# A change to a kernel

A Trainium2 kernel in raw Bass. Each change is traced through the code before it is run; then its result is given, and at the end why.

## The inputs

From the reference program:

~~~python
kernel_name = 'mk_lm_tower_d4_tok_ids512_r4_46eee4'
~~~

The reference program's inputs, by name, type and shape:

~~~text
x: int32 [2, 1024]
L0_tok_feature_table: float32 [121, 37]
L0_tok_special_embed: float32 [4, 128]
L0_tok_W1: float32 [37, 64]
L0_tok_b1: float32 [64]
L0_tok_W2: float32 [64, 128]
L0_tok_b2: float32 [128]
L0_attn_Wq: float32 [128, 128]
L0_attn_bq: float32 [128]
L0_attn_Wk: float32 [128, 128]
L0_attn_bk: float32 [128]
L0_attn_Wv: float32 [128, 128]
L0_attn_bv: float32 [128]
L0_ffn_fc1_w: float32 [512, 128]
L0_ffn_fc1_b: float32 [512]
L0_ffn_fc2_w: float32 [64, 512]
L0_ffn_fc2_b: float32 [64]
L1_attn_w_attn: float32 [128, 1544]
L1_attn_w_proj: float32 [512, 128]
L1_ffn_ln_g: float32 [128]
L1_ffn_ln_b: float32 [128]
L1_ffn_w_r: float32 [8, 128]
L1_ffn_b_r: float32 [8]
L1_ffn_W1: float32 [8, 128, 512]
L1_ffn_b1: float32 [8, 512]
L1_ffn_W2: float32 [8, 512, 128]
L1_ffn_b2: float32 [8, 128]
L2_attn_w_qkv: float32 [384, 128]
L2_attn_w_proj: float32 [128, 128]
L2_attn_b_proj: float32 [128]
L2_ffn_pos_w: float32 [128, 1, 3]
L2_ffn_pos_b: float32 [128]
L2_ffn_qkv_w: float32 [384, 128]
L2_ffn_qkv_b: float32 [384]
L2_ffn_wo_w: float32 [128, 128]
L2_ffn_wo_b: float32 [128]
L3_attn_Lambda_re: float32 [64]
L3_attn_Lambda_im: float32 [64]
L3_attn_B: float32 [64, 128, 2]
L3_attn_C: float32 [128, 64, 2]
L3_attn_D: float32 [128]
L3_attn_log_step: float32 [64]
L3_ffn_gate_w: float32 [128, 16]
L3_ffn_gate_b: float32 [16]
L3_ffn_shared_w1: float32 [128, 192]
L3_ffn_shared_b1: float32 [192]
L3_ffn_shared_w2: float32 [96, 128]
L3_ffn_shared_b2: float32 [128]
L3_ffn_shared_act: float32 [5]
L3_ffn_expert_w1: float32 [16, 128, 192]
L3_ffn_expert_b1: float32 [16, 192]
L3_ffn_expert_w2: float32 [16, 96, 128]
L3_ffn_expert_b2: float32 [16, 128]
L3_ffn_expert_act: float32 [16, 5]
~~~

## The kernel

This version passes the check below. Parts that the changes do not touch are left out, as marked.

~~~python
from contextlib import ExitStack
import numpy as np
import concourse.bass as bass
from concourse import mybir
F32 = mybir.dt.float32
I32 = mybir.dt.int32
ACT = mybir.ActivationFunctionType
ALU = mybir.AluOpType
AX = mybir.AxisListType
P = 128
D = 128
B = 2
S = 1024
N = B * S
TILES = N // P
CH = S // P
BF16 = mybir.dt.bfloat16
VOC = 121
EPS = 1e-5
BANK = 512
# ... lines 21 to 23 left out
    def sem(name):
        m.signals.append(nc.alloc_semaphore(prefix + name))
        return m.signals[-1]
# ... lines 27 to 69 left out
SCORE_UNITS = 10
SCORES = [("near", 0, 0), ("near", 1, 0), ("mid", 1, 0), ("near", 2, 0), ("far", 2, 0), ("far", 2, 1),
# ... lines 72 to 76 left out
def layernorm(nc, m, name, src, dst, dstT, gain=None, shift=None, loaded=None, fetch=None, pad=None):
    with ExitStack() as ctx:
        stats = ctx.enter_context(nc.sbuf_tensor(f"{name}_stats", [P, TILES, 6], F32))
        small = ctx.enter_context(nc.sbuf_tensor(f"{name}_small", [P, 8, TILES], F32))
        ps = ctx.enter_context(nc.psum_tensor(f"{name}_ps", [P, 4, BANK], F32))
        sem = signals(nc, m, f"{name}_")
        chain, var_ready, rstd_ready, normed, turned = (sem(x) for x in ("chain", "var_ready", "rstd_ready", "normed", "turned"))
        mean, rstd = small[:, 0, :], small[:, 1, :]
# ... lines 85 to 88 left out
        def _(dve):
            for k, of in enumerate(halves):
# ... lines 91 to 94 left out
                diff, sumsq, var = small[:, 2, of], small[:, 3, of], small[:, 4, of]
# ... lines 96 to 141 left out
def stage_l0_tables(nc, m, w):
    with ExitStack() as ctx:
        def sb(name, shape, dt=F32):
            return ctx.enter_context(nc.sbuf_tensor(f"l0_{name}", shape, dt))
        sem = signals(nc, m, "l0_")
# ... lines 147 to 159 left out
        stats, small = sb("stats", [VOC, 3, 6]), sb("small", [VOC, 5, 3])
        mean, rstd, diff, sumsq, var = (small[:, i, :] for i in range(5))
        ps_a, ps_e, ps_q, ps_k, ps_v, ps_s, ps_f, ps_t = (
# ... lines 163 to 179 left out
        cleared, filled, onehot_in, var_ready, rstd_ready, x_ready = (
            sem(x) for x in ("cleared", "filled", "onehot_in", "var_ready", "rstd_ready", "x_ready"))
# ... lines 182 to 218 left out
        def _(pe):
# ... lines 220 to 267 left out
            pe.matmul(ps_s[:, :], m.interp, m.fc1T[:, :, :].rearrange("p c d -> p (c d)"), start=True, stop=True).then_inc(w1f_ready, 1)
# ... lines 269 to 281 left out
        def _(act):
# ... lines 283 to 304 left out
            act.activation(m.wqkv0[:, :, :].rearrange("p c d -> p (c d)"), ps_t[:, 0:3 * P], ACT.Copy).then_inc(qkv_copied, 1)
# ... lines 306 to 319 left out
            act.activation(m.fc1T[:, :, :].rearrange("p c d -> p (c d)"), ps_t[:, :], ACT.Copy).then_inc(fc1T_in, 1)
# ... lines 321 to 333 left out
        def _(pool):
            pool.memset(special[:, :], 0.0).then_inc(cleared, 1)
            pool.memset(m.neghalf[:, :], -0.5).then_inc(filled, 1)
# ... lines 337 to 342 left out
            pool.wait_ge(var_ready, 1)
            pool.tensor_tensor(rstd[:, 0:1], var[:, 0:1], m.neghalf[0:VOC, 0:1], ALU.pow).then_inc(rstd_ready, 1)
# ... lines 345 to 353 left out
            pool.wait_ge(var_ready, 2)
            pool.tensor_tensor(rstd[:, 1:3], var[:, 1:3], m.neghalf[0:VOC, 0:2], ALU.pow).then_inc(rstd_ready, 1)
        @block.vector
        def _(dve):
# ... lines 358 to 368 left out
            dve.tensor_scalar(v_["turns"], v_["turns"], ROUND, None, ALU.subtract).then_inc(angle_step, 1)
# ... lines 370 to 377 left out
            def moments(of, step, first):
                dve.tensor_tensor(diff[:, of], stats[:, of, 1], stats[:, of, 4], ALU.subtract)
                dve.tensor_tensor(sumsq[:, of], stats[:, of, 2], stats[:, of, 5], ALU.add)
                dve.tensor_tensor(mean[:, of], stats[:, of, 1], stats[:, of, 4], ALU.add).then_inc(step, 1)
# ... lines 382 to 384 left out
                dve.scalar_tensor_tensor(diff[:, of], diff[:, of], 0.25, diff[:, of], ALU.mult, ALU.mult).then_inc(step, 1)
                dve.wait_ge(step, first + 2)
                dve.tensor_tensor(var[:, of], sumsq[:, of], diff[:, of], ALU.add).then_inc(var_ready, 1)
# ... lines 388 to 391 left out
            dve.bn_stats(stats[:, 0, :], emb[:, :]).then_inc(emb_step, 1)
            dve.wait_ge(emb_step, 2)
            moments(slice(0, 1), emb_step, 2)
            dve.wait_ge(rstd_ready, 1)
            dve.tensor_scalar(emb_n[:, :], emb[:, :], mean[:, 0:1], rstd[:, 0:1], ALU.subtract, ALU.mult).then_inc(emb_normed, 1)
# ... lines 397 to 410 left out
            dve.tensor_reduce(mx[:, :], ps_s[0:VOC, 0:B * VOC].rearrange("p (b v) -> p b v", b=B), AX.X, ALU.max).then_inc(max_step, 1)
# ... lines 412 to 434 left out
            dve.wait_ge(rstd_ready, 2)
# ... lines 436 to 438 left out
def stage_l0_ffn(nc, m, w):
    NP = N // 2
    with ExitStack() as ctx:
        def sb(name, shape, dt=F32):
            return ctx.enter_context(nc.sbuf_tensor(f"l0f_{name}", shape, dt))
        sem = signals(nc, m, "l0f_")
# ... lines 445 to 447 left out
        stats, small = sb("stats", [P, TILES, 6]), sb("small", [P, 5, TILES])
        mean, rstd, diff, sumsq, var = (small[:, i, :] for i in range(5))
        ps_s = ctx.enter_context(nc.psum_tensor("l0f_ps_s", [P, 2, BANK], F32))
        ps_h = ctx.enter_context(nc.psum_tensor("l0f_ps_h", [P, 2, BANK], F32))
        ps_c = ctx.enter_context(nc.psum_tensor("l0f_ps_c", [P, 2, BANK], F32))
        ps_o = ctx.enter_context(nc.psum_tensor("l0f_ps_o", [P, 2, BANK], F32))
        pairs_summed, pairs_copied = sem("pairs_summed"), sem("pairs_copied")
        hid_ready, hid_done, out_ready, out_done = (sem(x) for x in ("hid_ready", "hid_done", "out_ready", "out_done"))
        change_ready, change_done, looked = sem("change_ready"), sem("change_done"), sem("looked")
        ssm_step, bbar_ready, bbar_turned, bbar_in = (sem(x) for x in ("ssm_step", "bbar_ready", "bbar_turned", "bbar_in"))
        ln_step, var_ready, rstd_ready, normed, turned = (sem(x) for x in ("ln_step", "var_ready", "rstd_ready", "normed", "turned"))
# ... lines 459 to 465 left out
        def _(pe):
# ... lines 467 to 486 left out
            pe.transpose(ps_s[:, 0, ST:P], ssm.bbar[:, 1, :], m.ident[0:ST, 0:ST]).then_inc(bbar_turned, 1)
# ... lines 488 to 498 left out
            for t in range(TILES):
# ... lines 500 to 506 left out
                if t % 4 == 3:
                    ins.then_inc(out_ready, 1)
            pe.wait_ge(bbar_in, 1)
            for t in range(TILES):
                pe.wait_ge(normed, t + 1)
# ... lines 512 to 518 left out
        def _(act):
            for b in range(B):
                act.wait_ge(pairs_summed, b + 1)
                act.activation(sT[:, b * BANK:(b + 1) * BANK], ps_s[:, b, :], ACT.Copy).then_inc(pairs_copied, 1)
# ... lines 523 to 530 left out
            act.activation(ssm.w2[:, ST:P], ps_s[:, 0, 0:ST], ACT.Copy, scale=-1.0).then_inc(bbar_in, 1)
            act.activation(prime[:, :], m.pid, ACT.Exp, scale=-1.0)
            for g in range(GROUPS):
                act.wait_ge(turned, g + 1)
                act.activation(m.xnT[:, g * BANK:(g + 1) * BANK], turn_banks[g], ACT.Copy).then_inc(xnT_in, 1)
        @block.gpsimd
        def _(pool):
            for k, of in enumerate(halves):
                pool.wait_ge(var_ready, k + 1)
                pool.tensor_tensor(rstd[:, of], var[:, of], m.neghalf[:, of], ALU.pow).then_inc(rstd_ready, 1)
        @block.vector
        def _(dve):
# ... lines 543 to 566 left out
            dve.scalar_tensor_tensor(r.bbar[:, 0, :], r.B[:, :, 0], r.gr, r.tb[:, 0, :], ALU.mult, ALU.subtract).then_inc(bbar_ready, 1)
# ... lines 568 to 591 left out
            def moments(k):
# ... lines 593 to 596 left out
                dve.tensor_tensor(mean[:, of], stats[:, of, 1], stats[:, of, 4], ALU.add).then_inc(ln_step, 1)
# ... lines 598 to 600 left out
                dve.scalar_tensor_tensor(diff[:, of], diff[:, of], 0.25, diff[:, of], ALU.mult, ALU.mult).then_inc(ln_step, 1)
                dve.wait_ge(ln_step, 3 * k + 3)
                dve.tensor_tensor(var[:, of], sumsq[:, of], diff[:, of], ALU.add).then_inc(var_ready, 1)
            def normalise(k):
                dve.wait_ge(rstd_ready, k + 1)
                for t in range(k * CH, (k + 1) * CH):
                    dve.tensor_scalar(m.xn[:, t, :], m.h[:, t, :], mean[:, t:t + 1], rstd[:, t:t + 1],
                                      ALU.subtract, ALU.mult).then_inc(normed, 1)
            for g in range(GROUPS):
                dve.wait_ge(out_ready, g + 1)
                dve.tensor_copy(m.h[:, 4 * g:4 * g + 4, :], ps_o[:, g % 2, :].rearrange("p (t d) -> p t d", t=4)).then_inc(out_done, 1)
# ... lines 612 to 633 left out
SPLIT = 3 * 32
def router(nc, m, r, name, E, wrT, extra):
    G = E + extra
    with ExitStack() as ctx:
        def sb(x, shape, dt=F32):
            return ctx.enter_context(nc.sbuf_tensor(f"{name}_{x}", shape, dt))
        sem = signals(nc, m, f"{name}_")
        lg, left, pick, kept = (sb(x, [P, TILES, E]) for x in ("lg", "left", "pick", "kept"))
# ... lines 642 to 658 left out
        def _(dve):
# ... lines 660 to 684 left out
            link(dve.tensor_tensor(kept[:, :, :], kept[:, :, :], pick[:, :, :], ALU.add))
            dve.wait_ge(exps, 1)
            link(dve.tensor_tensor(r.gates[:, :, 0:E], r.gates[:, :, 0:E], kept[:, :, :], ALU.mult))
# ... lines 688 to 694 left out
        def sb(name, shape, dt=F32):
            return ctx.enter_context(nc.sbuf_tensor(f"l1f_{name}", shape, dt))
# ... lines 697 to 713 left out
TH, TW = 8, 16
def stage_l2_ffn(nc, m, w):
    with ExitStack() as ctx:
        def sb(name, shape, dt=F32):
            return ctx.enter_context(nc.sbuf_tensor(f"t_{name}", shape, dt))
        r = Core()
        r.xc = sb("xc", [P, N])
        r.v = sb("v", [P, TILES, TH, TW + 1])
# ... lines 722 to 725 left out
        sem = signals(nc, m, "t_")
# ... lines 727 to 733 left out
        def pad(pool):
            pool.memset(r.v[:, :, :, TW:TW + 1], 1.0)
# ... lines 736 to 739 left out
            for kind in range(2):
                pool.tensor_copy(r.wpad[:, kind, :, :].rearrange("p g (h x) -> p (g h) x", x=32)[:, :, 0:TW],
                                 m.wqkv3[:, kind, :].rearrange("p (gh d) -> p gh d", d=TW))
                pool.tensor_copy(r.brow[:, kind, :, :].rearrange("p g (h x) -> p (g h) x", x=32)[:, :, 0:TW],
                                 r.qkvb[:, kind * D:(kind + 1) * D].rearrange("p (gh d) -> p gh d", d=TW))
            pool.tensor_scalar(r.posw[:, 1:2], r.posw[:, 1:2], 1.0, None, ALU.add)
        layernorm(nc, m, "ln_l2f", m.h, m.xn, m.xnT, fetch=fetch, pad=pad)
        topk_attend(nc, m, r)
def topk_attend(nc, m, r):
    SC = float(D) ** -0.5
    PAIR, FIRST, AHEAD = 2 * TH, 8, 4
    KEPT = 4
    nc.disable_value_cache = True
    with ExitStack() as ctx:
        def sb(name, shape, dt=F32):
            return ctx.enter_context(nc.sbuf_tensor(f"ta_{name}", shape, dt))
        sem = signals(nc, m, "ta_")
        qT, kT = sb("qT", [P, 2, N]), sb("kT", [P, 2, N])
        vseq = sb("vseq", [P, CH, TH, 2 * TW])
        qz = sb("qz", [P, 2, TH, P])
        top, ntop = sb("top", [P, 2, 2, 8]), sb("ntop", [P, 4])
        left = sb("left", [P, 4, S])
        ex = sb("ex", [P, 4, S])
        exT = [t.rearrange("p (k j q) -> p k j q", j=CH, q=P)[:, k] for t in (sb("exT", [P, 4 * S])[:, :], m.xnT[:, :],
               m.xn[:, :, :].rearrange("p t d -> p (t d)")) for k in range(t.shape[1] // S)]
# ... lines 765 to 768 left out
        ps_s = ctx.enter_context(nc.psum_tensor("ta_ps_s", [P, 2, S], F32))
        ps_t = ctx.enter_context(nc.psum_tensor("ta_ps_t", [P, S], F32))
        ps_o = ctx.enter_context(nc.psum_tensor("ta_ps_o", [P, BANK], F32))
        ps_p = ctx.enter_context(nc.psum_tensor("ta_ps_p", [P, BANK], F32))
        proj_ready, proj_done, q_in, v_in = sem("proj_ready"), sem("proj_done"), sem("q_in"), sem("v_in")
        late_ready, late_done, late_v_ready, late_v_done = sem("late_ready"), sem("late_done"), sem("late_v_ready"), sem("late_v_done")
        max_done = [sem("first_max"), sem("second_max")]
        s_ready, s_free, first_out, left_ready, left_exp, kept, turned, exT_in = (
            sem(x) for x in ("s_ready", "s_free", "first_out", "left_ready", "left_exp", "kept", "turned", "exT_in"))
        acc_out, acc_turned, accT_in, shifted, rden_ready = (
            sem(x) for x in ("acc_out", "acc_turned", "accT_in", "shifted", "rden_ready"))
        values_done, o_ready, o_turned, oT_in, out_ready, out_in, out_used = (
# ... lines 781 to 786 stand in the diff
            at = Core()
            at.pair, at.item0, at.tile0 = pair, pair * PAIR, pair * 2
            at.key0 = [(pair + k) // (PAIRS // B) * S for k in range(2)]
            if not isinstance(pair, int):
                at.item0, at.tile0 = eng.snap(at.item0), eng.snap(at.tile0)
                if eng is nc.tensor:
                    at.key0 = [eng.snap(x) for x in at.key0]
            return at
        def steps(eng, step):
            for i in range(FIRST):
                step(place(eng, 0), i, False)
            with eng.Fori(0, PAIRS - 1) as pair:
                at = place(eng, pair)
                for i in range(FIRST, PAIR + FIRST):
                    step(at, i, False)
            for i in range(FIRST, PAIR + FIRST):
                step(place(eng, PAIRS - 1), i, True)
        def projected(seq, k):
            kind, grp, half = [(0, 0, 0), (1, 0, 0), (1, 0, 1), (0, 1, 0), (1, 1, 0), (1, 1, 1), (0, 0, 1), (0, 1, 1)][k]
            tokens = slice(seq * S + half * BANK, seq * S + (half + 1) * BANK)
            return kind, grp, tokens
        start_banks = [ps_t[:, 0:BANK], ps_t[:, BANK:2 * BANK], ps_o[:, :], ps_p[:, :]]
        @block.tensor
        def _(pe):
            def project(seq, k, bank):
                kind, grp, tokens = projected(seq, k)
                return pe.matmul(bank, r.wpad[:, kind, grp, :], r.xc[:, tokens], start=True, stop=True)
            def logits(at, i, begin=False):
# ... lines 815 to 820 left out
                pe.wait_ge(s_free, n + 1)
                for half in range(2):
                    ins = pe.matmul(ps_s[:, i % 2, half * BANK:(half + 1) * BANK], qz[:, odd, h, :],
                                    kT[:, grp, bass.ds(at.key0[i // PAIR] + half * BANK, BANK)], start=True, stop=True)
                ins.then_inc(s_ready, 1)
            def step(at, i, last):
                h, n = i % TH, at.item0 + i
                if i < FIRST:
                    if i >= 1:
                        pe.wait_ge(late_done, i)
                    project(1, i, ps_p[:, :]).then_inc(late_ready, 1)
                if i >= TH and h == 2:
                    tile = at.tile0 + (i // TH - 1)
                    pe.wait_ge(acc_out, tile + 2)
                    pe.wait_ge(out_used, tile + 1)
                    for grp in range(2):
                        ins = pe.transpose(ps_p[:, grp * P:(grp + 1) * P], acc[:, grp, :], m.ident)
                    ins.then_inc(acc_turned, 1)
                if i >= TH and h == 5:
                    tile = at.tile0 + (i // TH - 1)
                    pe.wait_ge(o_ready, tile + 1)
                    pe.transpose(ps_p[:, 0:P], o[:, :], m.ident).then_inc(o_turned, 1)
                if i >= TH and h == 6:
                    tile = at.tile0 + (i // TH - 1)
                    pe.wait_ge(oT_in, tile + 1)
                    pe.matmul(ps_p[:, 0:P], oT[:, :], m.wo[:, :], start=True, stop=False)
                    pe.matmul(ps_p[:, 0:P], m.one[0:1, :], r.wo_b[:, :], start=False, stop=True).then_inc(out_ready, 1)
# ... lines 848 to 854 stand in the diff
                if i < FIRST and i % 2 == 0:
                    if i >= 2:
                        pe.wait_ge(late_v_done, i // 2)
                    for k in range(2):
                        t, out = slice(S + (i + k) * P, S + (i + k + 1) * P), ps_o[:, (2 + k) * P:(3 + k) * P]
                        ins = pe.matmul(out, r.xc[:, t], m.wqkv3[:, 2, :], start=True, stop=True)
                    ins.then_inc(late_v_ready, 1)
                if i + AHEAD < PAIR or not last:
                    logits(at, i + AHEAD)
                if i < PAIR or not last:
                    if i % PAIR == 0:
                        pe.wait_ge(v_in, at.pair + (i // PAIR + 2))
                    if h % 4 == 3:
                        pe.wait_ge(exT_in, n + 1)
                        if h == 3:
# ... lines 870 to 876 stand in the diff
                        ins.then_inc(values_done, 1)
                if i == FIRST - 1:
                    pe.wait_ge(late_done, FIRST)
            def project_first(k):
                project(0, k, start_banks[k % 4]).then_inc(proj_ready, 1)
            for n in range(4):
                pe.matmul(ps_p[:, n:n + 1], r.brow[0:1, n // 2, n % 2, :], m.one[0:1, 0:1], start=True, stop=True)
            pe.matmul(ps_p[0:1, P:2 * P], r.bv[:, :], m.wo[:, :], start=True, stop=True).then_inc(b_ready, 1)
            spin(pe, m, ps_s[:, 0, 0:BANK], 4)
# ... lines 886 to 897 left out
            for t in range(CH):
                ins = pe.matmul(ps_t[:, t * P:(t + 1) * P], r.xc[:, t * P:(t + 1) * P], m.wqkv3[:, 2, :], start=True, stop=True)
            ins.then_inc(v_ready, 1)
            for i in range(2, AHEAD):
                logits(place(pe, 0), i, True)
            pe.wait_ge(q_in, 1)
            pe.wait_ge(v_done, 1)
# ... lines 905 to 910 stand in the diff
                act.activation(vseq[:, :, :, 0:TW + 1], r.v[:, bass.ds(tile, CH), :, :], ACT.Copy).then_inc(v_in, 1)
            def copy_projection(seq, k, bank):
                kind, grp, tokens = projected(seq, k)
                return act.activation((qT, kT)[kind][:, grp, tokens], bank, ACT.Identity, bias=r.bpad[:, kind, grp:grp + 1])
            def all_exp(at, i):
# ... lines 916 to 918 left out
                act.activation(ex[:, i % 4, :], ps_s[:, i % 2, :], ACT.Exp, bias=ntop[:, i % 4:i % 4 + 1], scale=SC).then_inc(s_free, 1)
# ... lines 920 to 922 left out
            def turn(at, i):
                act.wait_ge(turned, at.item0 + (i + 1))
                act.activation(exT[i % 8].rearrange("p j q -> p (j q)"), ps_t[:, :], ACT.Copy).then_inc(exT_in, 1)
            def step(at, i, last):
                h, n = i % TH, at.item0 + i
                if i + 1 < PAIR or not last:
                    all_exp(at, i + 1)
                if i < PAIR or not last:
                    act.wait_ge(left_ready, n + 1)
                    act.activation(left[:, i % 4, :], left[:, i % 4, :], ACT.Exp, bias=ntop[:, i % 4:i % 4 + 1], scale=SC).then_inc(left_exp, 1)
                if i >= TH and h == 1:
                    act.wait_ge(values_done, at.tile0 + i // TH)
                    act.activation(acc[:, :, :].rearrange("p g q -> p (g q)"), ps_o[:, 0:2 * P], ACT.Copy).then_inc(acc_out, 1)
                if i >= TH and h == 2:
                    act.wait_ge(acc_turned, at.tile0 + i // TH)
                    act.activation(accT[:, :], ps_p[:, 0:2 * P], ACT.Copy).then_inc(accT_in, 1)
# ... lines 939 to 945 stand in the diff
                    turn(at, i - 1)
                if i + 2 < PAIR or not last:
                    shift(at, i + 2)
                if i < FIRST:
                    act.wait_ge(late_ready, i + 1)
                    copy_projection(1, i, ps_p[:, :]).then_inc(late_done, 1)
                if i < FIRST and i % 2 == 1:
                    act.wait_ge(late_v_ready, i // 2 + 1)
                    act.activation(r.v[:, CH + i - 1:CH + i + 1, :, 0:TW],
                                   ps_o[:, 2 * P:4 * P].rearrange("p (t h d) -> p t h d", t=2, h=TH), ACT.Copy).then_inc(late_v_done, 1)
                if i == FIRST - 1:
                    act.wait_ge(late_v_done, FIRST // 2)
                if i == PAIR and not last:
                    act.wait_ge(values_done, at.tile0 + 2)
                    act.nop(nofuse=True)
                    fetch_values((at.pair + 1) // (PAIRS // B) * CH)
            act.activation(prime[:, :], m.pid, ACT.Exp, scale=-1.0)
            act.sem_inc(s_free, 2)
# ... lines 964 to 974 left out
            keep_projection(6)
            keep_projection(7)
            act.wait_ge(v_ready, 1)
            act.activation(r.v[:, 0:CH, :, 0:TW], ps_t[:, :].rearrange("p (t h d) -> p t h d", t=CH, h=TH), ACT.Copy).then_inc(v_done, 1)
            act.wait_ge(v_done, 1)
# ... lines 980 to 987 stand in the diff
                                             qT[:, grp, bass.ds(at.pair * (2 * P) + tile_rel * P, P)].unsqueeze(1).broadcast_to([P, 4, P]),
# ... lines 989 to 995 stand in the diff
                if i >= TH and h == 3:
                    tile = at.tile0 + (i // TH - 1)
                    by_head = accT[:, :].rearrange("p (h d) -> p h d", h=TH)
# ... lines 999 to 1005 stand in the diff
                    pool.tensor_tensor(hh, hh, out[:, :].unsqueeze(1), ALU.add).then_inc(out_used, 1)
                if i % TH == 2 and (i < TH or not last):
                    query(at, i // TH + 1)
                if i == FIRST - 1:
                    pool.wait_ge(late_done, FIRST)
            pool.memset(vseq[:, :, :, :], 0.0).then_inc(v_in, 1)
            pool.sem_inc(kept, KEPT)
            pool.sem_inc(out_used, 1)
            for grp in range(2):
                pool.wait_ge(proj_done, (1, 4)[grp])
                pool.tensor_tensor(qz[:, 0, 4 * grp:4 * grp + 4, :], qT[:, grp, 0:P].unsqueeze(1).broadcast_to([P, 4, P]),
# ... lines 1017 to 1022 stand in the diff
                dve.wait_ge(s_ready, at.item0 + (i + 1))
                dve.nop(nofuse=True)
                dve.max(top[:, i % 2, 0, :], ps_s[:, i % 2, :]).then_inc(max_done[0], 1)
            def first_replace(at, i):
                dve.wait_ge(max_done[0], at.item0 + (i + 1))
                dve.wait_ge(kept, at.item0 + (i + 1))
                dve.nop(nofuse=True)
                dve.match_replace(left[:, i % 4, :], top[:, i % 2, 0, :], ps_s[:, i % 2, :], -BIG).then_inc(first_out, 1)
            def second_max(at, i):
                dve.wait_ge(first_out, at.item0 + (i + 1))
                dve.nop(nofuse=True)
                dve.max(top[:, i % 2, 1, :], left[:, i % 4, :]).then_inc(max_done[1], 1)
            def second_replace(at, i):
# ... lines 1036 to 1041 stand in the diff
                    first_max(at, i + 1)
                if here:
                    second_max(at, i)
                if more:
# ... lines 1046 to 1051 stand in the diff
                    dve.reciprocal(rden[:, :], accT[:, :].rearrange("p (h d) -> p h d", h=TH)[:, :, TW]).then_inc(rden_ready, 1)
            for b in range(B):
                x, z = b * S, (b + 1) * S
                dve.tensor_scalar(r.xc[:, x:z], m.xnT[:, x:z], r.posw[:, 1:2], r.posb[:, 0:1], ALU.mult, ALU.add).then_inc(conv_step, 1)
                dve.wait_ge(conv_step, 3 * b + 1)
                dve.scalar_tensor_tensor(r.xc[:, x + 1:z], m.xnT[:, x:z - 1], r.posw[:, 0:1], r.xc[:, x + 1:z], ALU.mult, ALU.add)\
                   .then_inc(conv_step, 1)
                dve.wait_ge(conv_step, 3 * b + 2)
                dve.scalar_tensor_tensor(r.xc[:, x:z - 1], m.xnT[:, x + 1:z], r.posw[:, 2:3], r.xc[:, x:z - 1], ALU.mult, ALU.add)\
                   .then_inc(conv_step, 1)
                if b == 0:
                    dve.wait_ge(b_ready, 1)
                    dve.tensor_copy(r.bpad[:, :, :].rearrange("p a b -> p (a b)"), ps_p[:, 0:4]).then_inc(b_in, 1)
                    dve.tensor_tensor(r.wo_b[:, :], r.wo_b[:, :], ps_p[0:1, P:2 * P], ALU.add).then_inc(b_in, 1)
# ... lines 1066 to 1071 stand in the diff
        return ctx.enter_context(nc.sbuf_tensor(f"l3_{name}", shape, dt))
    r = Core()
    r.w1, r.w2, r.v1, r.v2, r.dd = (sb(x, [P, P]) for x in ("w1", "w2", "v1", "v2", "dd"))
# ... lines 1075 to 1081 stand in the diff
    with ExitStack() as ctx:
        def sb(name, shape, dt=F32):
            return ctx.enter_context(nc.sbuf_tensor(f"l3r_{name}", shape, dt))
        sem = signals(nc, m, "l3r_")
        z1, z2, z = sb("z1", [P, 2, BANK]), sb("z2", [P, 2, BANK]), sb("z", [P, 2, BANK])
        y, u, v = sb("y", [P, JOBS, BANK]), sb("u", [P, 2, BANK]), sb("v", [P, 2, BANK])
        ps_1 = ctx.enter_context(nc.psum_tensor("l3r_ps_1", [P, 2, BANK], F32))
        ps_2 = ctx.enter_context(nc.psum_tensor("l3r_ps_2", [P, 2, BANK], F32))
        ps_o = ctx.enter_context(nc.psum_tensor("l3r_ps_o", [P, 2, BANK], F32))
        bu_ready, bu_used, z_ready, y_ready, u_ready, v_ready, out_ready, out_used = (
            sem(k) for k in ("bu_ready", "bu_used", "z_ready", "y_ready", "u_ready", "v_ready", "out_ready", "out_used"))
        block = ctx.enter_context(nc.Block())
        @block.tensor
        def _(pe):
            def drive(j):
                if j >= 2:
                    pe.wait_ge(bu_used, j - 1)
                pe.matmul(ps_1[:, j % 2, :], r.w1[:, :], m.xnT[:, j * BANK:(j + 1) * BANK], start=True, stop=True)
                pe.matmul(ps_2[:, j % 2, :], r.w2[:, :], m.xnT[:, j * BANK:(j + 1) * BANK], start=True, stop=True).then_inc(bu_ready, 1)
            drive(0)
            for j in range(JOBS):
# ... lines 1103 to 1106 left out
                if j >= 2:
                    pe.wait_ge(out_used, j - 1)
                for t in range(4):
                    c = slice(t * P, (t + 1) * P)
                    pe.matmul(ps_o[:, j % 2, c], u[:, j % 2, c], r.v1[:, :], start=True, stop=False)
                    pe.matmul(ps_o[:, j % 2, c], v[:, j % 2, c], r.v2[:, :], start=False, stop=False)
                    ins = pe.matmul(ps_o[:, j % 2, c], m.xnT[:, j * BANK + t * P:j * BANK + (t + 1) * P], r.dd[:, :], start=False, stop=True)
                ins.then_inc(out_ready, 1)
        @block.vector
        def _(dve):
            def add(j):
                dve.wait_ge(out_ready, j + 1)
                hh = m.h[:, 4 * j:4 * j + 4, :]
                dve.tensor_tensor(hh, hh, ps_o[:, j % 2, :].rearrange("p (t d) -> p t d", t=4), ALU.add).then_inc(out_used, 1)
            for j in range(JOBS):
                k, c = j % 2, slice((j % 2) * BANK, (j % 2 + 1) * BANK)
# ... lines 1123 to 1132 left out
                if j >= 2:
                    dve.wait_ge(out_ready, j - 1)
# ... lines 1135 to 1139 left out
        def _(pool):
            for j in range(JOBS):
                k, c = j % 2, slice((j % 2) * BANK, (j % 2 + 1) * BANK)
                pool.wait_ge(y_ready, j + 1)
                if j >= 2:
                    pool.wait_ge(out_ready, j - 1)
                pool.tensor_tensor(v[:, k, :], y[:, j, :], r.sin[:, c], ALU.mult).then_inc(v_ready, 1)
L3_E, L3_I = 16, 96
def stage_l3_ffn(nc, m, w):
    G = L3_E + 1
    with ExitStack() as ctx:
        def sb(name, shape, dt=F32):
            return ctx.enter_context(nc.sbuf_tensor(f"l3f_{name}", shape, dt))
        r = Core()
        r.hT, r.gates = m.xnT, sb("gates", [P, TILES, G])
# ... lines 1155 to 1161 left out
        sem = signals(nc, m, "l3f_")
# ... lines 1163 to 1184 left out
def l3_expert_scalars(nc, m, r):
    G = L3_E + 1
    with ExitStack() as ctx:
        size, ex, clamp = (ctx.enter_context(nc.sbuf_tensor(f"l3s_{x}", [G, 2], F32)) for x in ("size", "ex", "clamp"))
        one = ctx.enter_context(nc.sbuf_tensor("l3s_one", [G, 6], F32))
        sem = signals(nc, m, "l3s_")
# ... lines 1191 to 1193 left out
        def _(act):
            act.wait_ge(dve_step, 1)
            act.activation(ex[:, :], size[:, :], ACT.Exp, scale=-1.0).then_inc(act_step, 1)
            act.wait_ge(dve_step, 2)
            act.activation(ex[:, :], ex[:, :], ACT.Ln).then_inc(act_step, 1)
# ... lines 1199 to 1219 left out
def l3_experts(nc, m, r, w):
    E, G, NB = L3_E, L3_E + 1, L3_BLOCKS
    SHARED, PAIRS = TILES // 2, TILES // 2 + B * NB // 2
# ... lines 1223 to 1225 left out
    with ExitStack() as ctx:
        def sb(name, shape, dt=F32):
            return ctx.enter_context(nc.sbuf_tensor(f"l3e_{name}", shape, dt))
        sem = signals(nc, m, "l3e_")
# ... lines 1230 to 1294 left out
        def _(pool):
            def scatter(b, t, k):
                pool.indirect_dma_start(r.rows_dram[b], bass.IndirectOffsetOnAxis(r.slot[:, k, b * CH + t:b * CH + t + 1], axis=0),
                                        m.xn[:, b * CH + t, :], None).then_inc(scattered[b], 16)
# ... lines 1299 to 1509 left out
def slots(nc, m, r, name, E, blocks, scale=None, warm=0):
    with ExitStack() as ctx:
        def sb(x, shape, dt=F32):
            return ctx.enter_context(nc.sbuf_tensor(f"{name}_{x}", shape, dt))
        sem = signals(nc, m, f"{name}_")
        kept, where = sb("kept", [P, TILES, E]), sb("where", [P, 2, TILES, E])
# ... lines 1516 to 1521 left out
        ps_t = ctx.enter_context(nc.psum_tensor(f"{name}_ps_t", [P, BANK], F32))
# ... lines 1523 to 1527 left out
        def _(pe):
            pe.wait_ge(dve_step, 1)
            pe.matmul(ps_t[:, 0:TILES * E], m.one, kept[:, :, :].rearrange("p t e -> p (t e)"), start=True, stop=True).then_inc(ranked, 1)
            pe.matmul(ps_r[:, 0:TILES * E], m.before, kept[:, :, :].rearrange("p t e -> p (t e)"), start=True, stop=True).then_inc(ranked, 1)
# ... lines 1532 to 1579 left out
def l1_ffn_early(nc, m, w):
    r = m.l1f
    r.rows_dram = [nc.dram_tensor(f"l1f_rows{b}", (L1_BLOCKS * P, D), F32).ap() for b in range(B)]
    sem = signals(nc, m, "l1f_")
    r.s_router, r.n_router = sem("router"), 48
    r.s_cleared, r.s_small = sem("cleared"), sem("small")
# ... lines 1586 to 1596 left out
    def sb(name, shape, dt=F32):
        return ctx.enter_context(nc.sbuf_tensor(f"l1f_{name}", shape, dt))
# ... lines 1599 to 1614 left out
def l1_norm(nc, m, r):
    with ExitStack() as ctx:
        stats = ctx.enter_context(nc.sbuf_tensor("ln_l1f_stats", [P, TILES, 6], F32))
        small = ctx.enter_context(nc.sbuf_tensor("ln_l1f_small", [P, 4, TILES], F32))
        wide = ctx.enter_context(nc.sbuf_tensor("ln_l1f_wide", [P, 2, 2, CH], F32))
        rates = ctx.enter_context(nc.sbuf_tensor("ln_l1f_rates", [P, 2, 2, CH], F32))
        ps = ctx.enter_context(nc.psum_tensor("ln_l1f_ps", [P, 4, BANK], F32))
        sem = signals(nc, m, "ln_l1f_")
        chain, var_ready, rate_ready, normed, turned, scaled = (
            sem(x) for x in ("chain", "var_ready", "rate_ready", "normed", "turned", "scaled"))
        mean, diff, sumsq, var = (small[:, i, :] for i in range(4))
# ... lines 1626 to 1628 left out
        def _(dve):
            for k, of in enumerate(halves):
# ... lines 1631 to 1636 left out
                dve.tensor_tensor(mean[:, of], stats[:, of, 1], stats[:, of, 4], ALU.add).then_inc(chain, 1)
# ... lines 1638 to 1640 left out
                dve.scalar_tensor_tensor(diff[:, of], diff[:, of], 0.25, diff[:, of], ALU.mult, ALU.mult).then_inc(chain, 1)
                dve.wait_ge(chain, 4 * k + 3)
                dve.tensor_tensor(var[:, of], sumsq[:, of], diff[:, of], ALU.add).then_inc(chain, 1)
                dve.wait_ge(chain, 4 * k + 4)
                dve.tensor_scalar(wide[:, k, 0, :], var[:, of], 1.0 + EPS, EPS * EPS, ALU.mult, ALU.add)
                dve.tensor_scalar(wide[:, k, 1, :], var[:, of], EPS, None, ALU.add).then_inc(var_ready, 1)
            for t in range(TILES):
                if t % CH == 0:
                    dve.wait_ge(rate_ready, t // CH + 1)
                dve.tensor_scalar(r.hn[:, t, :], m.h[:, t, :], mean[:, t:t + 1], rates[:, t // CH, 0, t % CH:t % CH + 1],
                                  ALU.subtract, ALU.mult).then_inc(normed, 1)
# ... lines 1652 to 1655 left out
        def _(pool):
            half_power = m.neghalf[:, :].rearrange("p (a t) -> p a t", a=2)
            for k in range(2):
                pool.wait_ge(var_ready, k + 1)
                pool.tensor_tensor(rates[:, k, :, :], wide[:, k, :, :], half_power, ALU.pow).then_inc(rate_ready, 1)
# ... lines 1661 to 1665 left out
        def _(pe):
            spin(pe, m, ps[:, 3, :], 8)
            for t in range(TILES):
                pe.wait_ge(normed, t + 1)
# ... lines 1670 to 1680 left out
def l1_experts_l2_attn(nc, m, r, w):
    E, NB = 8, L1_BLOCKS
# ... lines 1683 to 1686 left out
    with ExitStack() as ctx:
        def sb(name, shape, dt=F32):
            return ctx.enter_context(nc.sbuf_tensor(f"l1e_{name}", shape, dt))
        sem = signals(nc, m, "l1e_")
# ... lines 1691 to 1718 left out
        stats, small = sb("stats", [P, TILES, 6]), sb("small", [P, 4, TILES])
        rstd, diff, sumsq, var = (small[:, i, :] for i in range(4))
# ... lines 1721 to 1725 left out
        ps = ctx.enter_context(nc.psum_tensor("l1e_ps", [P, 8, BANK], F32))
        ps_x, ps_u, ps_d, ps_b = (ps[:, 2 * i:2 * i + 2, :] for i in range(4))
        ps_q, ps_y, ps_t = ps[:, 0:4, :], ps[:, 4:6, :], ps[:, 6, :]
# ... lines 1729 to 1739 left out
        ln_step, var_ready, rstd_ready, h_turned, hT_in = (sem(x) for x in ("ln_step", "var_ready", "rstd_ready", "h_turned", "hT_in"))
# ... lines 1741 to 1743 left out
        av_ready, qk_pool, summed, oT_in, spread, y_in, regrouped, yT_in, out_ready, out_used = (
# ... lines 1745 to 2153 left out
def spin(pe, m, bank, n):
    for _ in range(n):
        pe.matmul(bank[:, 0:256], m.ident, m.consts[:, 0:256], start=True, stop=True)
def l1_retention(nc, m, early):
    FAR, MID, NEAR = 0, 1, 2
    RING = 3
    with ExitStack() as ctx:
        def sb(name, shape, dt=F32):
            return ctx.enter_context(nc.sbuf_tensor(f"l1h_{name}", shape, dt))
        sem = signals(nc, m, "l1h_")
# ... lines 2164 to 2170 left out
        spread = m.xn[:, 2:14, :].rearrange("p t d -> p (t d)").rearrange("p (t z) -> p t z", z=SPLIT)
# ... lines 2172 to 2182 left out
        work = ctx.enter_context(nc.psum_tensor("l1h_work", [P, 4, BANK], F32))
# ... lines 2184 to 2189 left out
        den_step, normed, out_filled, added = (sem(x) for x in ("den_step", "normed", "out_filled", "added"))
# ... lines 2191 to 2261 left out
        def _(pe):
# ... lines 2263 to 2280 left out
            def log(n, k):
# ... lines 2282 to 2285 left out
                else:
                    bank = aux_bank()
# ... lines 2288 to 2290 left out
            def col_(n, b):
                pe.wait_ge(LT_in, (1, 3)[b])
                bank = work[:, 2, :] if b == 0 else aux_bank()
# ... lines 2294 to 2303 left out
            def gap(n, k):
                b, quad, c, pair = n // 2, n % 2, k // 2, k % 2
                split_ready(pe, 2 * b + c // 2)
                bank = aux_bank()
# ... lines 2308 to 2311 left out
            def out(n, c):
                pe.wait_ge(normed, 4 * n + c + 1)
                bank = aux_bank()
# ... lines 2315 to 2345 left out
            def values(n, u):
# ... lines 2347 to 2355 left out
                last = u == SCORE_UNITS - 1 or SCORES[u + 1][1] != c
# ... lines 2357 to 2605 left out
    def sb(name, shape, dt=F32):
        return ctx.enter_context(nc.sbuf_tensor(name, shape, dt))
# ... lines 2608 to 2612 left out
    m.ident, m.interp, m.pairmean, m.one = (part[x] for x in ("ident", "interp", "pairmean", "one"))
    m.ropecos, m.ropesin, m.expand, m.pid = (part[x] for x in ("ropecos", "ropesin", "expand", "pid"))
    m.quarter, m.order, m.before, m.firsts = part["quarter"], part["order"], part["before"], part["firsts"]
    m.plain = part["plain"]
    m.h, m.xn, m.xnT = sb("h", [P, TILES, D]), sb("xn", [P, TILES, D]), sb("xnT", [P, N])
    m.gate_x, m.gate_w = m.xn[:, 0, :], m.xn[:, 1, :]
    m.neghalf = sb("neghalf", [P, TILES])
# ... lines 2620 to 2628 left out
    def sb(name, shape, dt=F32):
        return ctx.enter_context(nc.sbuf_tensor(name, shape, dt))
# ... lines 2631 to 2640 left out
    r.B, r.C, r.D = sb("l3p_B", [SSM_ST, D, 2]), sb("l3p_C", [P, SSM_ST, 2]), sb("l3p_D", [P, 1])
    r.par, r.small = sb("l3p_par", [P, 3]), sb("l3p_small", [P, 32])
# ... lines 2643 to 2684 left out
~~~

## The check

Each version is built for the chip and then run in the instruction-level simulator with its race detector on. The run must end, and the outputs must be finite and agree with the reference within bounds. A version can fail by a data race, a semaphore race, a deadlock, NaN or inf, wrong values, a read of memory that it has not written, or a refusal by the build. The simulator fills memory that was never written with NaN and refuses most reads of bytes that still belong to an earlier tile.

## Change 1, to the kernel above

~~~diff
--- before.py
+++ after.py
@@ -781,6 +781,11 @@
             sem(x) for x in ("values_done", "o_ready", "o_turned", "oT_in", "out_ready", "out_in", "out_used"))
         b_ready, b_in, conv_step, q_first, v_ready, v_done = (
             sem(x) for x in ("b_ready", "b_in", "conv_step", "q_first", "v_ready", "v_done"))
+        stats, small = sb("stats", [P, TILES, 6]), sb("small", [P, 5, TILES])
+        mean, rstd = small[:, 0, :], small[:, 1, :]
+        norm_step, var_ready, rstd_ready, normed, norm_turned, last_kept, last_added = (
+            sem(x) for x in ("norm_step", "var_ready", "rstd_ready", "normed", "norm_turned", "last_kept", "last_added"))
+        groups = [slice(0, 8), slice(8, TILES - 1), slice(TILES - 1, TILES)]
         block = ctx.enter_context(nc.Block())
         PAIRS = TILES // 2
         def place(eng, pair):
@@ -848,7 +853,14 @@
                 if i < PAIR or not last:
                     if i >= 1:
                         pe.wait_ge(exT_in, at.item0 + i)
-                    pe.wait_ge(kept, n + (KEPT + 1))
+                    if last and i == PAIR - 1:
+                        for j in range(CH):
+                            for q in range(3):
+                                pe.matmul(ps_o[32 * q:32 * q + 2 * TW, P:2 * P], vseq[:, j, 4 + q, :],
+                                          exT[(i - 3 + q) % 8][:, j, :], start=(j == 0), stop=(j == CH - 1))
+                        pe.wait_ge(last_kept, 1)
+                    else:
+                        pe.wait_ge(kept, n + (KEPT + 1))
                     for j in range(CH):
                         ins = pe.transpose(ps_t[:, j * P:(j + 1) * P], ex[:, i % 4, j * P:(j + 1) * P], m.ident)
                     ins.then_inc(turned, 1)
@@ -870,7 +882,7 @@
                             pe.wait_ge(acc_out, at.tile0 + (i // TH + 1))
                         grp = h // 4
                         for j in range(CH):
-                            for q in range(4):
+                            for q in range(3 if last and i == PAIR - 1 else 0, 4):
                                 ins = pe.matmul(ps_o[32 * q:32 * q + 2 * TW, grp * P:(grp + 1) * P], vseq[:, j, 4 * grp + q, :],
                                                 exT[(i - 3 + q) % 8][:, j, :], start=(j == 0), stop=(j == CH - 1))
                     if h == TH - 1:
@@ -905,6 +917,15 @@
             pe.wait_ge(proj_done, 8)
             pe.wait_ge(conv_step, 6)
             steps(pe, step)
+            pe.wait_ge(s_free, PAIRS * PAIR + 2)
+            pe.wait_ge(exT_in, PAIRS * PAIR)
+            for t in range(TILES):
+                if t == TILES - 1:
+                    spin(pe, m, ps_t[:, 0:BANK], 3)
+                pe.wait_ge(normed, t + 1)
+                ins = pe.transpose(ps_s[:, t // 8, (t % 8) * P:(t % 8 + 1) * P], m.xn[:, t, :], m.ident)
+                if t % 4 == 3 or t == TILES - 2:
+                    ins.then_inc(norm_turned, 1)
         @block.scalar
         def _(act):
             def fetch_values(tile):
@@ -939,7 +960,7 @@
                 if i >= TH and h == 5:
                     act.wait_ge(o_turned, at.tile0 + i // TH)
                     act.activation(oT[:, :], ps_p[:, 0:P], ACT.Copy).then_inc(oT_in, 1)
-                if i >= TH and h == 6:
+                if i >= TH and h == 6 and not (last and i > PAIR):
                     act.wait_ge(out_ready, at.tile0 + i // TH)
                     act.activation(out[:, :], ps_p[:, 0:P], ACT.Copy).then_inc(out_in, 1)
                 if 1 <= i <= PAIR or (i > PAIR and not last):
@@ -980,8 +1001,15 @@
             act.wait_ge(v_in, 1)
             fetch_values(0)
             steps(act, step)
+            for k, (a, b) in enumerate(((0, 4), (4, 8), (8, 12), (12, TILES - 1), (TILES - 1, TILES))):
+                act.wait_ge(norm_turned, k + 1)
+                act.activation(m.xnT[:, a * P:b * P], ps_s[:, a // 8, a % 8 * P:(a % 8 + b - a) * P], ACT.Copy)
         @block.gpsimd
         def _(pool):
+            def normalizer(k):
+                of = groups[k]
+                pool.wait_ge(var_ready, k + 1)
+                pool.tensor_tensor(rstd[:, of], small[:, 4, of], m.neghalf[:, of], ALU.pow).then_inc(rstd_ready, 1)
             def query(at, tile_rel):
                 for grp in range(2):
                     ins = pool.tensor_tensor(qz[:, tile_rel % 2, 4 * grp:4 * grp + 4, :],
@@ -989,7 +1017,7 @@
                                              m.quarter.unsqueeze(2).broadcast_to([P, 4, P]), ALU.mult)
                 ins.then_inc(q_in, 1)
             def step(at, i, last):
-                if i < PAIR or not last:
+                if i < PAIR - 1 or not last:
                     pool.wait_ge(left_exp, at.item0 + (i + 1))
                     pool.tensor_tensor(ex[:, i % 4, :], ex[:, i % 4, :], left[:, i % 4, :], ALU.subtract).then_inc(kept, 1)
                 h = i % TH
@@ -999,7 +1027,9 @@
                     pool.wait_ge(rden_ready, tile + 1)
                     pool.tensor_tensor(o[:, :].rearrange("p (h d) -> p h d", h=TH), by_head[:, :, 0:TW],
                                        rden[:, :].unsqueeze(2).broadcast_to([P, TH, TW]), ALU.mult).then_inc(o_ready, 1)
-                if i >= TH and h == 7:
+                if last and i in (PAIR, PAIR + 1):
+                    normalizer(i - PAIR)
+                if i >= TH and h == 7 and not (last and i > PAIR):
                     tile = at.tile0 + (i // TH - 1)
                     pool.wait_ge(out_in, tile + 1)
                     hh = m.h[:, bass.ds(tile, 1), :]
@@ -1017,6 +1047,7 @@
                                    m.quarter.unsqueeze(2).broadcast_to([P, 4, P]), ALU.mult).then_inc((q_first, q_in)[grp], 1)
             pool.wait_ge(proj_done, 8)
             steps(pool, step)
+            normalizer(2)
         @block.vector
         def _(dve):
             def first_max(at, i):
@@ -1036,6 +1067,54 @@
                 dve.wait_ge(max_done[1], at.item0 + (i + 1))
                 dve.nop(nofuse=True)
                 dve.match_replace(left[:, i % 4, :], top[:, i % 2, 1, :], left[:, i % 4, :], -BIG).then_inc(left_ready, 1)
+            def spread(k):
+                of = groups[k]
+                diff, sumsq, var = small[:, 2, of], small[:, 3, of], small[:, 4, of]
+                dve.wait_ge(norm_step, 3 * k + 1)
+                dve.tensor_tensor(diff, stats[:, of, 1], stats[:, of, 4], ALU.subtract)
+                dve.tensor_tensor(sumsq, stats[:, of, 2], stats[:, of, 5], ALU.add)
+                dve.tensor_tensor(mean[:, of], stats[:, of, 1], stats[:, of, 4], ALU.add).then_inc(norm_step, 1)
+                dve.wait_ge(norm_step, 3 * k + 2)
+                dve.tensor_scalar(mean[:, of], mean[:, of], 0.5, None, ALU.mult)
+                dve.tensor_scalar(sumsq, sumsq, 1.0 / D, EPS, ALU.mult, ALU.add)
+                dve.scalar_tensor_tensor(diff, diff, 0.25, diff, ALU.mult, ALU.mult).then_inc(norm_step, 1)
+                dve.wait_ge(norm_step, 3 * k + 3)
+                dve.tensor_tensor(var, sumsq, diff, ALU.add).then_inc(var_ready, 1)
+            def measure(a, b):
+                for t in range(a, b):
+                    ins = dve.bn_stats(stats[:, t, :], m.h[:, t, :])
+                return ins
+            def normalize(a, b):
+                for t in range(a, b):
+                    dve.tensor_scalar(m.xn[:, t, :], m.h[:, t, :], mean[:, t:t + 1], rstd[:, t:t + 1],
+                                      ALU.subtract, ALU.mult).then_inc(normed, 1)
+            def first_norms():
+                dve.wait_ge(out_used, TILES - 1)
+                measure(0, 5)
+                k = (PAIR - 1) % 4
+                dve.wait_ge(left_exp, PAIRS * PAIR)
+                dve.tensor_tensor(ex[:, k, :], ex[:, k, :], left[:, k, :], ALU.subtract).then_inc(last_kept, 1)
+                measure(5, 8).then_inc(norm_step, 1)
+                spread(0)
+                measure(8, TILES - 2)
+                dve.wait_ge(out_used, TILES)
+                measure(TILES - 2, TILES - 1).then_inc(norm_step, 1)
+                spread(1)
+                dve.wait_ge(values_done, TILES)
+                dve.wait_ge(rstd_ready, 1)
+                normalize(0, 5)
+            def last_norms():
+                t = TILES - 1
+                normalize(5, 8)
+                dve.wait_ge(rstd_ready, 2)
+                normalize(8, t)
+                dve.wait_ge(out_ready, TILES)
+                dve.tensor_tensor(m.h[:, t, :], m.h[:, t, :], ps_p[:, 0:P], ALU.add).then_inc(last_added, 1)
+                dve.wait_ge(last_added, 1)
+                measure(t, TILES).then_inc(norm_step, 1)
+                spread(2)
+                dve.wait_ge(rstd_ready, 3)
+                normalize(t, TILES)
             def step(at, i, last):
                 more, here = i + 1 < PAIR or not last, i < PAIR or not last
                 if more:
@@ -1046,6 +1125,8 @@
                     first_replace(at, i + 1)
                 if here:
                     second_replace(at, i)
+                if last and i == PAIR:
+                    first_norms()
                 if i >= TH and i % TH == 3:
                     tile = at.tile0 + (i // TH - 1)
                     dve.wait_ge(accT_in, tile + 1)
@@ -1066,6 +1147,7 @@
             first_max(place(dve, 0), 0)
             first_replace(place(dve, 0), 0)
             steps(dve, step)
+            last_norms()
 SSM_ST = 64
 def ssm_memory(nc, m, ctx):
     def sb(name, shape, dt=F32):
@@ -1075,7 +1157,6 @@
     r.cos, r.sin, r.fade = sb("cos", [P, S]), sb("sin", [P, S]), sb("fade", [P, 1])
     m.ssm = r
 def stage_l3_attn(nc, m, w):
-    layernorm(nc, m, "ln_l3a", m.h, m.xn, m.xnT)
     ssm_run(nc, m, m.ssm)
 def ssm_run(nc, m, r):
     JOBS = N // BANK
~~~

### Trace

1. The hunks, in order.
- Setup: `stats`, `small`, seven semaphores, and `groups` = tiles 0-7, 8-14, 15.
- PE step, last pair, i=15: three quadrants of group 1 go into `ps_o` early; `last_kept` replaces `kept`.
- PE values: `range(3,4)` on that trip.
- PE tail: 16 transposes of `m.xn` into `ps_s`, a spin on `ps_t`, and `norm_turned`.
- ACT: the `out` copy is dropped for i=22; five copies `ps_s` to `m.xnT` are added.
- Pool: `normalizer`; no subtraction for item 127; no add for tile 15.
- DVE: `spread`, `measure`, `normalize`, `first_norms`, `last_norms`.
- `stage_l3_attn`: the `layernorm` call is removed.

2. Setup. `stats` is 384 bytes and `small` 320 bytes per partition, small growth. PSUM holds `ps_s` 4 banks, `ps_t` 2, `ps_o` 1, `ps_p` 1, which is 8 and unchanged. `small[:, 4, :]` exists because the shape is `[P, 5, TILES]`.

3. Early values at i=15. Here item0=112, tile0=14, n=127. `pe.wait_ge(exT_in, at.item0 + i)` asks 127, so items up to 126 are turned. The slots are `exT[(12+q)%8]` = 4, 5, 6, holding items 12, 13, 14 of the pair. The later loop takes q=3: slot 7, head 7, after `exT_in` 128. Is `ps_o` free? At i=11 PE waited for `acc_out` >= 14+2=16, and the h==2 line `acc_out, tile + 2` shows that value means tile 14 is copied out. Each q owns one 32-partition quadrant, so its start flag on j=0 clears no other quadrant's bits. Closed.

4. Who finishes item 127? Pool stops at i=14. DVE waits `left_exp` 128 and subtracts on slot 15%4=3 of `ex` and `left`, then increments `last_kept`. PE transposes that slot after `last_kept` 1. No printed wait needs `kept` for item 127: `first_replace` asks at most 128, and `kept` ends at 4+127=131. Closed.

5. Could `first_norms` deadlock? It runs at DVE step 16.
- `out_used` starts at 1, so 15 means tiles 0-13 are added and 16 means tile 14 too.
- Tile 14's chain runs at i=9, 10, 11, 13, 14, 15; its DVE part is step 11, already past. Pool's guard `not (last and i > PAIR)` keeps i=15.
- `values_done` 16 needs PE step 15, which needs `last_kept` (already issued by DVE) and then ACT `turn(at, 15)` in ACT step 16. None waits for later DVE work.
- Pool's `normalizer(0)` and `normalizer(1)` at i=16 and 17 need `var_ready` 1 and 2, both raised before the `values_done` wait.
- Pool's `rden_ready` 16 comes from DVE step 19, after `first_norms`.
No cycle appears.

6. `norm_step` counts. The measure gives 1, `spread(0)` gives 2 and 3; the measure gives 4, `spread(1)` gives 5 and 6; the measure gives 7. The waits are 1, 2, 3; 4, 5, 6; 7, 8, 9. The increment sits on the last of each set of DVE instructions, and the Trainium skill describes that engine's queue as strict FIFO. Tile 14 is measured only after `out_used` 16. Variance is `sumsq/D + EPS + diff*diff/4`, and the mean is the halved sum. The numbers agree.

7. `m.xn` is also `exT` slots 6 and 7. DVE writes it only after `values_done` 16, which rides on the last values matmul of tile 15. `m.xnT` holds slots 4 and 5; ACT writes it after `norm_turned`, issued by PE after those matmuls. Closed.

8. Tile 15. PE at i=22 raises `out_ready` to 16; DVE waits for 16 and adds one PSUM input, `ps_p[:, 0:P]`. PE does not touch `ps_p` afterwards. `last_added` orders the `bn_stats`. PE at i=18 asks `out_used` >= 16, still met. `normalizer(2)` matches `rstd_ready` 3. Closed.

9. PE tail, earlier readers. `s_free` ends at 2+128=130 and the wait is `PAIRS * PAIR + 2` = 130. `normed` comes from DVE after all its `ps_s` reads. The spin on `ps_t` follows `exT_in` 128. Closed.

10. PE tail, banks. Each `ps_s[:, x, :]` has 1024 fp32, two banks. Tiles 0-3, 4-7, 8-11 and 12-15 take `ps_s` banks 0, 1, 2 and 3. `norm_turned` is raised at t=3, 7, 11, 14, 15. ACT's fourth copy, `(12, TILES - 1)`, waits for 4 and reads columns 512-895 of `ps_s[:, 1, :]`, that is bank 3. Tile 15 is written at columns 896-1023, bank 3 as well, across the same four quadrants.

11. What orders the tile-15 transpose after that ACT read? PE's wait right before it is `normed` 16, with nothing from ACT after the `s_free` and `exT_in` waits of step 9. `normed` 16 follows DVE's `rstd_ready` 3, Pool's `var_ready` 3, DVE's `last_added` and PE's `out_ready` 16. ACT's part in tile 15's chain ends with the `oT_in` copy at i=21, before its fourth copy is issued, and the five ACT copies carry no increment. So the ACT read and the PE write are unordered. The bytes are disjoint, but the Trainium skill's PSUM page says TensorE writing and ScalarE reading one bank and quadrant together is a collision even on disjoint columns, and asks for guarding by bank.

12. Is overlap likely in time? After `normed` 15 the DVE/Pool chain has an add, `bn_stats`, seven small operations, a pow and a normalize, against one 384-column copy. The copy normally ends first. The fault therefore depends on whether the detector judges by order or by coincidence in time. The first three copies have whole banks to themselves.

13. Removed layernorm. `m.xn` and all 16 tiles of `m.xnT` are produced here, with no gain or shift to lose. Pool's last add of `m.h` previously reached the next block with no printed wait after it, so the same block boundary must carry the last ACT copy; the boundary's code is not printed.

14. Counts, slots, values and progress hold. The one open place is bank 3 of `ps_s`: the fourth ACT copy against the tile-15 transpose, with no semaphore between them. A detector that judges PSUM by bank and by ordering would report this first; one that needs actual overlap would probably let the version pass. The forecast leans to the bank conflict, with considerable doubt.

Verdict before the run: it fails with a data race (chance of passing: 47 in 100).

### Result

The version failed with a data race.

~~~text
PsumBankConflict: PSUM bank conflict (core 0): PE WRITE(ta_ps_s) and the earlier Activation READ(ta_ps_s) both use PSUM bank 3, partitions 0-31, and nothing orders them: the earlier instruction is Activation instruction #991 and engine PE is only synchronized with Activation instructions through #987.
Prior Instruction I-11499 : ACT Activation wait:S[ta_norm_turned]>=4 out=[dt.float32@xnT_set+1536:[[2048, 128], [1, 384]]] in=[dt.float32@ta_ps_s_set+1536:[[2048, 128], [1, 384]], 0, 1, 0] func=ActivationFunctionType.Copy 
Current Instruction I-10711 :  PE Matmult wait:S[ta_normed]>=16 out=[dt.float32@ta_ps_s_set+1920:[[2048, 128], [1, 128]]] in=[dt.float32@consts_set:[[2998, 128], [1, 128]], dt.float32@xn_set+1920:[[2048, 128], [1, 128]]] start_tensor_calc=True stop_tensor_calc=True is_transpose=True tile_size=(128, 128) tile_position=(0, 0)  update:S[ta_norm_turned]++1
~~~

## Trying a fix

Steps 10 and 11 found this fault. PE I-10711, after `ta_normed` 16, writes tile 15 at column 896 of `ps_s[:, 1, :]`; ACT I-11499, #991, is the fourth copy, reading columns 512-895. Both use bank 3, and PE knows ACT only through #987, before the copies.

~~~diff
--- before.py
+++ after.py
@@ -924,5 +924,6 @@
                     spin(pe, m, ps_t[:, 0:BANK], 3)
                 pe.wait_ge(normed, t + 1)
-                ins = pe.transpose(ps_s[:, t // 8, (t % 8) * P:(t % 8 + 1) * P], m.xn[:, t, :], m.ident)
+                bank = ps_t if t == TILES - 1 else ps_s[:, t // 8, :]
+                ins = pe.transpose(bank[:, (t % 8) * P:(t % 8 + 1) * P], m.xn[:, t, :], m.ident)
                 if t % 4 == 3 or t == TILES - 2:
                     ins.then_inc(norm_turned, 1)
@@ -1004,5 +1005,6 @@
             for k, (a, b) in enumerate(((0, 4), (4, 8), (8, 12), (12, TILES - 1), (TILES - 1, TILES))):
                 act.wait_ge(norm_turned, k + 1)
-                act.activation(m.xnT[:, a * P:b * P], ps_s[:, a // 8, a % 8 * P:(a % 8 + b - a) * P], ACT.Copy)
+                bank = ps_t if a == TILES - 1 else ps_s[:, a // 8, :]
+                act.activation(m.xnT[:, a * P:b * P], bank[:, a % 8 * P:(a % 8 + b - a) * P], ACT.Copy)
         @block.gpsimd
         def _(pool):
~~~

Tile 15 moves to columns 896-1023 of `ps_t`, its second bank; the spin keeps to the first. ACT's last earlier read of `ps_t` is behind `exT_in` 128, which PE awaits, and the last copy still waits for `norm_turned` 5. No count or space total changes. The remaining risk is a second fault hidden behind the first, above all at the following block, whose boundary is not printed. Chance of passing: 88 in 100.

The patched version passed the check.

The pass confirms that moving tile 15 to `ps_t` columns 896-1023 removes the conflict and that no second fault was hidden behind it in this check; the patched version was not run on a chip. The patch cures the fault: the two accesses no longer share a bank. It adds no wait or semaphore, and gives up neither the split copies nor the spin. The two edits were tested only together.

## Why change 1 failed

The deciding rule, from the Trainium skill's PSUM page and the check's bank message, is order by bank and quadrant, whatever the columns. The lines are new: before the change, the removed `layernorm` call held its own `ps`, in a separate stage.

On a chip, overlap would raise `PSUM_COLLISION` and can corrupt the read. The long DVE and Pool chain makes overlap improbable, but nothing in the failing version forbids it; not run.

The trace in hindsight. Steps 10 and 11 decided it. Step 12's doubt is settled: the detector judges by ordering. The result does not show whether the two accesses would overlap in time. The patched version's pass supports step 9, on whose `exT_in` wait its use of `ps_t` rests. Step 3 inferred the offset of `acc_out` from a wait, since its starting value is left out, and step 13 rested on the unprinted block boundary.

To carry over. When two engines access PSUM, check by bank and quadrant, not by column, that a chain of waits or a block boundary orders the accesses that share both, or move one of them to another bank or quadrant. A split drain copy whose last tile arrives later is one such case. A wait on the data's producer does not by itself cover it.
